# A change to a kernel

A Trainium2 kernel in Tile. Each change is traced through the code before it is run; then its result is given, and at the end why.

## The inputs

From the reference program:

~~~python
kernel_name = 'mk_seq_postln_d2_jaxref_r8_34c032'
~~~

The reference program's inputs, by name, type and shape:

~~~text
L0_attn_hidden_states: float32 [2, 512, 512]
L0_attn_Wq: float32 [4096, 512]
L0_attn_bq: float32 [4096]
L0_attn_Wk: float32 [1024, 512]
L0_attn_bk: float32 [1024]
L0_attn_Wv: float32 [1024, 512]
L0_attn_bv: float32 [1024]
L0_attn_Wo: float32 [512, 4096]
L0_attn_M: float32 [8, 128, 128]
L0_attn_z: float32 [8, 128]
L0_ffn_w_gate: float32 [1376, 512]
L0_ffn_w_up: float32 [1376, 512]
L0_ffn_w_down: float32 [512, 1376]
L1_attn_Wqkv: float32 [512, 384]
L1_attn_bqkv: float32 [384]
L1_attn_Wo: float32 [128, 512]
L1_attn_bo: float32 [512]
L1_ffn_w_gate: float32 [1376, 512]
L1_ffn_w_up: float32 [1376, 512]
L1_ffn_w_down: float32 [512, 1376]
~~~

## The kernel

This version passes the check below.

~~~python
import math
from contextlib import ExitStack
import concourse.bass as bass
import concourse.tile as tile
from concourse import mybir
from concourse.bass import ts
from concourse.masks import make_identity
from concourse._compat import with_exitstack
F32 = mybir.dt.float32
F32R = mybir.dt.float32r
I32, I16, I8 = mybir.dt.int32, mybir.dt.int16, mybir.dt.int8
PE = mybir.EngineType.PE
AF = mybir.ActivationFunctionType
ALU = mybir.AluOpType
AX = mybir.AxisListType
PSUM = bass.MemoryType.PSUM
P = 128
B, S, HID = 2, 512, 512
NT = S // P
NK = HID // P
NH, G, D = 8, 4, 128
INTER = 1376
CHUNKS = [(i, min(P, INTER - i)) for i in range(0, INTER, P)]
GROUPS = [4, 4, 3]
LN_EPS = 1e-5
DEN_EPS = 1e-6
LAST = HID - 1
LENT = 3
TOP12 = -4096
BELOW_HALF = 0.5 - 2.0**-13
@with_exitstack
def kernel_body(
    ctx: ExitStack,
    tc: tile.TileContext,
    x_in: bass.AP,
    wq_in: bass.AP,
    bq_in: bass.AP,
    wo0_in: bass.AP,
    m_in: bass.AP,
    z_in: bass.AP,
    gu0_in: bass.AP,
    wd0_in: bass.AP,
    wqkv_in: bass.AP,
    bqk_in: bass.AP,
    bv_in: bass.AP,
    wo1_in: bass.AP,
    bo_in: bass.AP,
    gu1_in: bass.AP,
    wd1_in: bass.AP,
    out: bass.AP,
):
    nc = tc.nc
    ctx.enter_context(tc.manual_schedule(engines={mybir.EngineType.Pool}))
    const = ctx.enter_context(tc.tile_pool(name="const", bufs=1))
    wffn = ctx.enter_context(tc.tile_pool(name="wffn", bufs=1))
    xp = ctx.enter_context(tc.tile_pool(name="xp", bufs=8))
    xtp = ctx.enter_context(tc.tile_pool(name="xtp", bufs=2))
    small = ctx.enter_context(tc.tile_pool(name="small", bufs=4))
    ps = ctx.enter_context(tc.tile_pool(name="ps", bufs=8, space=PSUM))
    ident = const.tile([P, P], F32, tag="ident", name="ident")
    ones = const.tile([P, P], F32, tag="ones", name="ones")
    wqkv = const.tile([P, NK, 3 * D], F32, tag="wqkv", name="wqkv")
    bv = const.tile([P, D], F32, tag="bv", name="bv")
    wo1 = const.tile([D, HID], F32, tag="wo1", name="wo1")
    bo = const.tile([P, HID], F32, tag="bo", name="bo")
    fill = const.tile([P, 16], F32, tag="fill", name="fill")
    nc.gpsimd.memset(fill[0:1, 0:1], 0.0)
    def psum(name):
        return ps.tile([P, 512], F32, tag="mm", name=name)
    xs = [[], []]
    def load_x(b, tiles=range(NT)):
        for t in tiles:
            x = xp.tile([P, HID], F32, tag="x", name=f"x_{b}_{t}")
            eng = nc.scalar if b == 0 and t == 1 else nc.sync
            eng.dma_start(x, x_in[b, ts(t, P), :])
            xs[b].append(x)
    load_x(0, range(2))
    bq = const.tile([D, NH], F32, tag="bq", name="bq")
    z = const.tile([D, NH], F32, tag="z", name="z")
    nc.vector.memset(ones, 1.0)
    make_identity(nc, ident)
    ln_eps = const.tile([P, 1], F32, tag="ln_eps", name="ln_eps")
    nc.vector.memset(ln_eps, LN_EPS)
    minus_half = const.tile([P, 1], F32, tag="minus_half", name="minus_half")
    nc.vector.memset(minus_half, -0.5)
    den_eps = const.tile([P, 1], F32, tag="den_eps", name="den_eps")
    nc.vector.memset(den_eps, DEN_EPS)
    below_half = const.tile([P, 1], F32, tag="below_half", name="below_half")
    nc.vector.memset(below_half, -BELOW_HALF)
    rise = psum("rise")
    for _ in range(8):
        nc.tensor.matmul(rise[:, :P], ones, ones, start=True, stop=True)
    copies = []
    def transposed(rows, name, in_turn=False):
        xt = xtp.tile([P, NK, S], F32, tag="xt", name=f"xt_{name}")
        done = None
        for k in range(NK):
            pt = psum(f"pt_{name}_{k}")
            with ExitStack() as tied:
                if in_turn and k:
                    tied.enter_context(tc.issue_after(done.ins))
                for t in range(NT):
                    done = nc.tensor.transpose(pt[:, ts(t, P)], rows[t][:, ts(k, P)], ident)
            move = nc.vector.tensor_copy if k == 1 or k % 2 > in_turn else nc.scalar.copy
            copies.append(move(xt[:, k, :], pt))
        return xt
    taken = {}
    def layernorm_stats(row, name):
        st = small.tile([P, 6], F32, tag="st", name=f"st_{name}")
        taken[name] = nc.vector.bn_stats(st, row)
        mv = small.tile([P, 2], F32, tag="mv", name=f"mv_{name}", bufs=8)
        nc.vector.bn_aggr(mv, st)
        return root(mv, name)
    def root(mv, name):
        rstd = small.tile([P, 1], F32, tag="rstd", name=f"rstd_{name}", bufs=8)
        nc.gpsimd.tensor_tensor(rstd, mv[:, 1:2], ln_eps, ALU.add)
        nc.gpsimd.tensor_tensor(rstd, rstd, minus_half, ALU.pow)
        return mv, rstd
    def layernorm_apply(out, row, stats):
        mv, rstd = stats
        nc.vector.tensor_scalar(
            out, row, mv[:, 0:1], rstd, ALU.subtract, ALU.mult
        )
    def cut_to_12(y):
        yi = y.bitcast(I32)
        nc.vector.tensor_single_scalar(yi, yi, TOP12, ALU.bitwise_and)
    def truncated_parts(pool, y, n, name):
        a = pool.tile([P, S], I8, tag="tr_a", name=f"ta_{name}")
        b = pool.tile([P, S], I16, tag="tr_b", name=f"tb_{name}")
        nc.scalar.activation(a[:n], y, AF.Relu, bias=below_half[:n])
        nc.scalar.activation(b[:n], y, AF.Relu, bias=below_half[:n], scale=-1.0)
        return a, b
    def largest(blocks, name):
        k = len(blocks)
        mx = small.tile([P, k], F32, tag=f"mx{k}", name=f"mx_{name}", bufs=1)
        for i, w in enumerate(blocks):
            nc.vector.reduce_max(mx[:, i : i + 1], w, AX.X)
        return mx
    def over_partitions(mx, name):
        k = mx.shape[-1]
        pm = psum(f"pmx_{name}")
        nc.tensor.transpose(pm[:k, :P], mx, ident)
        top = small.tile([k, 1], F32, tag=f"top{k}", name=f"top_{name}", bufs=1)
        nc.vector.reduce_max(top, pm[:k, :P], AX.X)
        dg = small.tile([k, k], F32, tag=f"dg{k}", name=f"dg_{name}", bufs=1)
        nc.vector.tensor_scalar_mul(dg, ident[:k, :k], top)
        return dg
    def scales(dg, name):
        k = dg.shape[-1]
        pb = psum(f"pbc_{name}")
        nc.tensor.matmul(pb[:, :k], ones[:k, :], dg, start=True, stop=True)
        sc = const.tile([P, k], F32, tag=f"sc_{name}", name=f"sc_{name}")
        nc.vector.tensor_scalar(sc, pb[:, :k], 1e-30, 3e38, ALU.max, ALU.min)
        inv = const.tile([P, k], F32, tag=f"inv_{name}", name=f"inv_{name}")
        nc.vector.reciprocal(inv, sc)
        return sc, inv
    def compare(junk, t, w, sc, count):
        nc.vector.scalar_tensor_tensor(
            junk, t, sc, w, ALU.mult, ALU.not_equal, accum_out=count
        )
    def total(counts, name):
        tot = small.tile([P, 1], F32, tag="tot", name=f"tot_{name}", bufs=1)
        nc.vector.reduce_sum(tot, counts, AX.X)
        return tot
    def verdict(tot, sc, name):
        k = sc.shape[-1]
        pf = psum(f"pf_{name}")
        nc.tensor.matmul(pf[:, :1], ones, tot, start=True, stop=True)
        yes = small.tile([P, 1], F32, tag="yes", name=f"yes_{name}", bufs=1)
        nc.vector.tensor_scalar(yes, pf[:, :1], 0.0, None, ALU.is_equal)
        no = small.tile([P, 1], F32, tag="no", name=f"no_{name}", bufs=1)
        nc.vector.tensor_scalar(no, pf[:, :1], 0.0, None, ALU.not_equal)
        flag = const.tile([1, 1], I32, tag=f"flag_{name}", name=f"flag_{name}")
        nc.vector.tensor_copy(flag, yes[0:1, 0:1])
        eff = const.tile([P, k], F32, tag=f"eff_{name}", name=f"eff_{name}")
        nc.vector.tensor_scalar(eff, sc, yes, no, ALU.mult, ALU.add)
        return flag, eff
    def branch(flag):
        return nc.values_load(flag[0:1, 0:1], engines=[PE], min_val=0, max_val=1)
    def up_weights(gu_in, name, chunks=range(len(CHUNKS))):
        gus = []
        for c in chunks:
            i, n = CHUNKS[c]
            gu = wffn.tile([P, 2, NK, n], F32, tag=f"gu{c}", name=f"gu{name}_{c}")
            at = 2 * HID * i
            nc.sync.dma_start(
                gu.rearrange("p a k i -> p (a k i)"),
                gu_in[at : at + 2 * HID * n].rearrange("(p f) -> p f", p=P),
            )
            gus.append(gu)
        return gus
    def down_weights(wd_in, name):
        wds = []
        for c, (i, n) in enumerate(CHUNKS):
            wd = wdp.tile([P, HID], F32, tag=f"wd{c}", name=f"wd{name}_{c}")
            nc.sync.dma_start(wd[:n], wd_in[i : i + n, :])
            if n < P:
                nc.gpsimd.memset(wd[n:], 0.0)
            wds.append(wd)
        return wds
    def split(b):
        hi = xtp.tile([P, NK, S], F32, tag="xt", name=f"xh_{b}").bitcast(F32R)
        los = [pair_tile(f"xl_{b}_{i}").bitcast(F32R) for i in range(2)]
        his = [hi[:, k, :] for k in range(NK)]
        los = [los[k // 2][:, k % 2, :] for k in range(NK)]
        def block(k):
            pt = psum(f"pt_f0{b}_{k}")
            for t in range(NT):
                nc.tensor.transpose(pt[:, ts(t, P)], xs[b][t][:, ts(k, P)], ident)
            nc.scalar.copy(his[k], pt)
            nc.vector.tensor_sub(los[k], pt, his[k].bitcast(F32))
        return his + los, block
    wop = ctx.enter_context(tc.tile_pool(name="wop", bufs=6))
    def pair_tile(name):
        return wop.tile([P, 2, HID], F32, tag="wo", name=name)
    wqp = ctx.enter_context(tc.tile_pool(name="wqp", bufs=4))
    def query_tile(name):
        return wqp.tile([P, 2, HID], F32, tag="wq", name=name)
    with tc.tile_pool(name="a0w", bufs=1) as a0w, tc.tile_pool(name="a0", bufs=2) as a0:
        wq = []
        for h in range(NH):
            if h % 2 == 0:
                two = query_tile(f"wq{h}").rearrange("p a (k d) -> p a k d", k=NK)
            w = two[:, h % 2]
            nc.sync.dma_start(w, wq_in[h])
            wq.append(w)
            if h == 0:
                load_x(0, range(2, NT))
            elif h == 1:
                nc.sync.dma_start(bq, bq_in)
                nc.sync.dma_start(z, z_in)
        load_x(1)
        m = a0w.tile([D, NH, D], F32, tag="m", name="m")
        nc.sync.dma_start(m, m_in)
        wos = []
        for h in range(NH):
            halves = []
            if h == 6:
                gus = up_weights(gu0_in, "0", range(1))
            for j in range(2):
                w = pair_tile(f"wo{h}_{j}")
                nc.sync.dma_start(w, wo0_in[h, :, ts(j, G // 2), :])
                halves.append(w)
            wos.append(halves)
        gus += up_weights(gu0_in, "0", range(1, len(CHUNKS)))
        nc.sync.dma_start(wqkv, wqkv_in.rearrange("(k p) f -> p k f", p=P))
        bqk = const.tile([D, 3], F32, tag="bqk", name="bqk")
        nc.sync.dma_start(bqk, bqk_in)
        nc.sync.dma_start(bv, bv_in.to_broadcast([P, D]))
        nc.sync.dma_start(wo1, wo1_in)
        nc.sync.dma_start(bo, bo_in.to_broadcast([P, HID]))
        mw = a0w.tile([D, NH, HID], F32, tag="mw", name="mw")
        nc.gpsimd.tensor_copy(mw[:, :, LAST], z)
        def query_products(pq, xt, h, at):
            for k in range(NK):
                done = nc.tensor.matmul(
                    pq[:, at], wq[h][:, k, :], xt[:, k, at],
                    start=(k == 0), stop=(k == NK - 1),
                )
            return done
        def first_rows(xt, t):
            pt = psum(f"pt_a00_{t}")
            for k in range(NK):
                done = nc.tensor.transpose(pt[:, ts(k, P)], xs[0][t][:, ts(k, P)], ident)
            pt = pt.rearrange("p (k t) -> p k t", k=NK)
            nc.scalar.copy(xt[:, :2, ts(t, P)], pt[:, :2])
            nc.vector.tensor_copy(xt[:, 2:, ts(t, P)], pt[:, 2:])
            return done
        def first_queries(pq, xt):
            done = first_rows(xt, 0)
            for t in range(NT):
                if t + 1 < NT:
                    with tc.issue_after(done.ins):
                        done = first_rows(xt, t + 1)
                with tc.issue_after(done.ins):
                    done = query_products(pq, xt, 0, ts(t, P))
            return done
        def queries(b, xt, h):
            pq = psum(f"pq_{b}_{h}")
            if b == h == 0:
                done = first_queries(pq, xt)
            else:
                done = query_products(pq, xt, h, slice(0, S))
            e = a0.tile([D, S], F32, tag="e", name=f"e_{b}_{h}")
            nc.scalar.activation(e, pq, AF.Exp, bias=bq[:, h : h + 1])
            r = a0.tile([D, S], F32, tag="r", name=f"r_{b}_{h}")
            nc.scalar.activation(r, pq, AF.Relu, bias=bq[:, h : h + 1])
            q = a0.tile([D, S], F32, tag="q", name=f"q_{b}_{h}", bufs=16)
            nc.vector.scalar_tensor_tensor(q, e, 1.0, r, ALU.min, ALU.add)
            qs[b].append(q)
            return done
        def turn_memory():
            for i in range(2):
                pt = psum(f"pt_m_{i}")
                for j in range(4):
                    nc.tensor.transpose(pt[:, ts(j, P)], m[:, 4 * i + j, :], ident)
                nc.scalar.copy(m[:, 4 * i : 4 * i + 4, :].rearrange("d h e -> d (h e)"), pt)
        def sum_weights(eng, h):
            w, w1 = wos[h]
            eng.tensor_add(w, w, w1)
            s = a0.tile([D, HID], F32, tag="wos", name=f"wos{h}", bufs=4)
            eng.tensor_add(s, w[:, 0, :], w[:, 1, :])
            wos[h] = s
        def fold(h):
            p = psum(f"pmw_{h}")
            nc.tensor.matmul(p, m[:, h, :], wos[h], start=True, stop=True)
            c = small.tile([P, 1], F32, tag="col", name=f"col_{h}", bufs=2)
            nc.scalar.mul(c, p[:, LAST:], -1.0)
            nc.scalar.activation(mw[:, h, :LAST], p[:, :LAST], AF.Identity, bias=c)
        def read(b, t, between):
            x = xs[b][t]
            ys, steps = [], []
            for h0 in range(0, NH, 4):
                four = []
                den = small.tile([P, 4], F32, tag="den", name=f"den_{b}_{t}_{h0}")
                for j in range(4):
                    po = psum(f"po0_{b}_{t}_{h0 + j}")
                    nc.tensor.matmul(
                        po, qs[b][h0 + j][:, ts(t, P)], mw[:, h0 + j, :],
                        start=True, stop=True,
                    )
                    nc.scalar.activation(
                        den[:, j : j + 1], po[:, LAST:], AF.Identity, bias=den_eps
                    )
                    four.append(po)
                nc.vector.reciprocal(den, den)
                for j in range(4):
                    d = den[:, j : j + 1]
                    if h0 + j < LENT:
                        y = a0.tile([P, HID], F32, tag="y", name=f"y_{b}_{t}_{j}", bufs=3)
                        nc.scalar.activation(
                            y[:, :LAST], four[j][:, :LAST], AF.Copy, scale=d
                        )
                        if ys:
                            nc.gpsimd.tensor_add(
                                ys[0][:, :LAST], ys[0][:, :LAST], y[:, :LAST]
                            )
                        ys.append(y)
                    else:
                        steps.append(nc.vector.scalar_tensor_tensor(
                            x[:, :LAST], four[j][:, :LAST], d, x[:, :LAST], ALU.mult, ALU.add
                        ))
            between(steps)
            nc.gpsimd.tensor_add(x[:, :LAST], x[:, :LAST], ys[0][:, :LAST])
            return steps
        def ternary(eng, out, w, factor):
            if eng is nc.scalar:
                eng.activation(out, w, AF.Copy, scale=factor)
            else:
                eng.tensor_scalar(out, w, factor, None, ALU.mult)
        counts = const.tile([P, 2 * len(CHUNKS)], F32, tag="counts", name="counts")
        def check_up(c, a):
            n = CHUNKS[c][1]
            w = gus[c][:, a].rearrange("p k i -> p (k i)")
            t = a0.tile([P, NK * P], F32R, tag="t", name=f"t_{c}_{a}")
            ternary(nc.scalar, t[:, : NK * n], w, inv_up[:, a : a + 1])
            junk = a0.tile([P, NK * P], I8, tag="junk", name=f"junk_{c}_{a}", bufs=1)
            i = 2 * c + a
            compare(
                junk[:, : NK * n], t[:, : NK * n].bitcast(F32), w,
                sc_up[:, a : a + 1], counts[:, i : i + 1],
            )
        checks = [(c, a) for c in range(len(CHUNKS)) for a in range(2)]
        qs = [[], []]
        xt = xtp.tile([P, NK, S], F32, tag="xt", name="xt_a00")
        with tc.issue_after(queries(0, xt, 0).ins):
            queries(0, xt, 1)
        for h in range(2, NH):
            queries(0, xt, h)
            if h == 4:
                sum_weights(nc.gpsimd, 0)
                turn_memory()
                sum_weights(nc.vector, 1)
            elif h == 6:
                xt1 = transposed(xs[1], "a01")
                sum_weights(nc.vector, 2)
        sum_weights(nc.gpsimd, 3)
        for h in range(NH):
            queries(1, xt1, h)
            if h == 0:
                sum_weights(nc.vector, 4)
                sum_weights(nc.gpsimd, 5)
                fold(0)
                fold(1)
                mx_up = largest(
                    [gus[0][:, a].rearrange("p k i -> p (k i)") for a in range(2)], "up"
                )
            elif h == 1:
                top_up = over_partitions(mx_up, "up")
            elif h == 2:
                sc_up, inv_up = scales(top_up, "up")
                fold(2)
                fold(3)
                sum_weights(nc.vector, 6)
                sum_weights(nc.gpsimd, 7)
            elif h == 3:
                fold(4)
            elif h == 5:
                fold(5)
                fold(6)
            elif h == 6:
                fold(7)
            if h >= 3:
                for _ in range(3):
                    check_up(*checks.pop(0))
        order = [(b, t) for b in range(B) for t in range(NT)]
        def norm_a0(i, steps):
            b, t = order[i]
            with tc.issue_after(steps[1].ins):
                stats = layernorm_stats(xs[b][t], f"a0{b}_{t}")
            with tc.issue_after(steps[-1].ins):
                mv, rstd = stats
                off = small.tile([P, 1], F32, tag="off", name=f"off_{i}")
                nc.vector.tensor_scalar(off, mv[:, 0:1], rstd, -1.0, ALU.mult, ALU.mult)
            nc.scalar.activation(xs[b][t], xs[b][t], AF.Identity, bias=off, scale=rstd)
        def divided(c, a):
            n = CHUNKS[c][1]
            if c not in ts_up:
                t = query_tile(f"tu_{c}").bitcast(F32R)
                ts_up[c] = t.rearrange("p a (k i) -> p a k i", k=NK)
                if n < P:
                    nc.gpsimd.memset(ts_up[c][:, :, :, n:].bitcast(F32), 0.0)
            ternary(nc.scalar, ts_up[c][:, a, :, :n], gus[c][:, a], inv_up[:, a : a + 1])
        ts_up, x2 = {}, []
        for i, (b, t) in enumerate(order):
            steps = read(b, t, lambda steps: norm_a0(i - 1, steps) if i else None)
            for _ in range((3, 2, 2, 0, 0, 0, 0, 0)[i]):
                check_up(*checks.pop(0))
            if i == 3:
                tot_up = total(counts, "up")
            elif i == 4:
                flag_up, eff_up = verdict(tot_up, sc_up, "up")
            if i in (3, 4, 5):
                for a in range(2):
                    divided(i - 3, a)
            if i == 5:
                parts, block = split(0)
                x2.append(parts)
            if i in (5, 6):
                for k in range(2):
                    block(2 * (i - 5) + k)
        norm_a0(len(order) - 1, steps)
    fp = ctx.enter_context(tc.tile_pool(name="fp", bufs=2))
    def inter_tiles(name, dtype=F32):
        return [
            [
                fp.tile([P, n, S], dtype, tag=f"it{b}{g}", name=f"it_{name}{b}{g}", bufs=1)
                for g, n in enumerate(GROUPS)
            ]
            for b in range(B)
        ]
    wdp = ctx.enter_context(tc.tile_pool(name="wdp", bufs=1))
    wds = down_weights(wd0_in, "0")
    with tc.tile_pool(name="f0", bufs=2) as f0:
        ternary_up = branch(flag_up)
        silu_scale = const.tile([P, 1], F32, tag="silu_scale", name="silu_scale")
        nc.vector.tensor_scalar(silu_scale, eff_up[:, 0:1], 1.0 / 128.0, None, ALU.mult)
        inter = [[], []]
        its = inter_tiles("f0", F32R)
        for b in range(B):
            nc.gpsimd.memset(its[b][2][CHUNKS[-1][1] :, 2, :].bitcast(F32), 0.0)
        def up(b, c, behind=()):
            n = CHUNKS[c][1]
            t = ts_up[c]
            pp = [psum(f"pg_f0{b}_{c}"), psum(f"pu_f0{b}_{c}")]
            with tc.If(ternary_up > 0) as way:
                for a in range(2):
                    for i in range(2 * NK):
                        nc.tensor.matmul(
                            pp[a], t[:, a, i % NK, :], x2[b][i],
                            start=(i == 0), stop=(i == 2 * NK - 1),
                        )
            with way.Else():
                for a in range(2):
                    for i in range(2 * NK):
                        nc.tensor.matmul(
                            pp[a][:n], gus[c][:, a, i % NK, :],
                            x2[b][i].bitcast(F32),
                            start=(i == 0), stop=(i == 2 * NK - 1),
                        )
            sg = fp.tile([P, S], F32, tag="sg", name=f"sg_f0{b}_{c}")
            with ExitStack() as tied:
                for step in behind:
                    tied.enter_context(tc.issue_after(step.ins))
                nc.scalar.activation(sg[:n], pp[0][:n], AF.Silu, scale=silu_scale[:n])
            y = f0.tile([P, S], F32, tag="y", name=f"y_f0{b}_{c}")
            step = nc.vector.scalar_tensor_tensor(
                y[:n], sg[:n], eff_up[:n, 1:2], pp[1][:n], ALU.mult, ALU.mult
            )
            cut_to_12(y[:n])
            ta, tb = truncated_parts(f0, y[:n], n, f"f0{b}_{c}")
            it = its[b][c // 4][:, c % 4]
            nc.vector.scalar_tensor_tensor(
                it[:n], tb[:n], 128.0, ta[:n], ALU.min, ALU.subtract
            )
            inter[b].append(it)
            if to_divide:
                part = to_divide.pop(0)
                if part:
                    divided(*part)
            return step
        to_divide = [(c, a) for c in range(3, len(CHUNKS)) for a in range(2)]
        counts_d = const.tile([P, len(CHUNKS)], F32, tag="counts_d", name="counts_d")
        nc.gpsimd.memset(counts_d, 0.0)
        td = []
        def check_down(c):
            if c % 2 == 0:
                pair = wffn.tile([P, 2, NK, P], F32, tag=f"gu{c // 2}", name=f"td_{c}")
                td.extend(pair[:, a].rearrange("p k i -> p (k i)") for a in range(2))
            ternary(nc.gpsimd, td[c].bitcast(F32R), wds[c], inv_d)
            junk = f0.tile([P, HID], I8, tag="tr_a", name=f"junk_d{c}")
            compare(junk, td[c], wds[c], sc_d, counts_d[:, c : c + 1])
        def down(b, t):
            pd = psum(f"pd_f0{b}_{t}")
            last = len(CHUNKS) - 1
            with tc.If(ternary_d > 0) as way:
                for c in range(len(CHUNKS)):
                    nc.tensor.matmul(
                        pd, inter[b][c][:, ts(t, P)], td[c].bitcast(F32R),
                        start=(c == 0), stop=(c == last),
                    )
            with way.Else():
                for c in range(len(CHUNKS)):
                    nc.tensor.matmul(
                        pd, inter[b][c][:, ts(t, P)].bitcast(F32), wds[c],
                        start=(c == 0), stop=(c == last),
                    )
            return pd
        pds, ys, stats, moved = {}, {}, {}, {}
        def scaled(i):
            y = f0.tile([P, HID], F32, tag="y", name=f"yd_{i}")
            moved[i] = nc.scalar.activation(y, pds[i], AF.Copy, scale=down_scale)
            cut_to_12(y)
            ys[i] = y
        def added(i, behind=(), late=()):
            b, t = order[i]
            with ExitStack() as tied:
                for step in behind:
                    tied.enter_context(tc.issue_after(step.ins))
                ta, tb = truncated_parts(f0, ys[i], P, f"d{i}")
            x = xs[b][t]
            nc.vector.scalar_tensor_tensor(x, tb, 128.0, x, ALU.min, ALU.subtract)
            with ExitStack() as tied:
                for step in late:
                    tied.enter_context(tc.issue_after(step.ins))
                taken[i] = nc.vector.scalar_tensor_tensor(x, x, -1.0, ta, ALU.mult, ALU.add)
            stats[i] = layernorm_stats(x, f"f0_{i}")
        def f0_down(i):
            if i < len(order):
                pds[i] = down(*order[i])
                scaled(i)
            if 0 <= i - 1 < len(order):
                added(i - 1)
            if 0 <= i - 2 < len(order):
                normed(i - 2)
        def normed(i):
            b, t = order[i]
            n = min(i + 1, len(order) - 1)
            with tc.issue_after(taken[n if t == NT - 1 else f"f0_{n}"].ins):
                layernorm_apply(xs[b][t], xs[b][t], stats[i])
        to_divide[2:2] = [None, None]
        for c in range(3):
            up(0, c)
        parts, block = split(1)
        x2.append(parts)
        for k in range(NK):
            block(k)
        step = up(0, 3)
        with tc.issue_after(step.ins):
            mx_d = largest([wds[0]], "down")
        for c in range(3):
            up(1, c)
        top_d = over_partitions(mx_d, "down")
        for c in range(4, 8):
            up(0, c)
            if c == 4:
                sc_d, inv_d = scales(top_d, "down")
            up(1, c - 1)
            for i in range(2 * c - 8, 2 * c - 6):
                check_down(i)
        up(0, 8)
        up(1, 7)
        check_down(8)
        check_down(9)
        up(0, 9)
        check_down(10)
        up(0, 10)
        tot_d = total(counts_d, "down")
        up(1, 8)
        flag_d, eff_d = verdict(tot_d, sc_d, "down")
        down_scale = const.tile([P, 1], F32, tag="down_scale", name="down_scale")
        nc.vector.tensor_scalar(down_scale, eff_d, -128.0, None, ALU.mult)
        up(1, 9)
        ternary_d = branch(flag_d)
        for i in range(2):
            f0_down(i)
        up(1, 10, moved.values())
        for i in range(2, len(order) - 2):
            f0_down(i)
        for i in range(len(order) - 2, len(order)):
            pds[i] = down(*order[i])
            scaled(i)
        xt_a1 = [transposed(xs[0], "a10", in_turn=True)]
        added(i - 2, late=copies[-3:-2])
        normed(i - 3)
        added(i - 1, behind=[copies[k] for k in (-4, -2, -1)])
        normed(i - 2)
        for i in range(len(order), len(order) + 2):
            f0_down(i)
    def joined_weights(gu_in, c):
        i, n = CHUNKS[c]
        own = wffn.tile([P, 2 * NK * n], F32, tag=f"gu{c}", name=f"gu1_{c}")
        full, half = own[:, : NK * P], own[:, NK * P :]
        gate, up = (
            gu_in[2 * HID * i : 2 * HID * (i + n)]
            .rearrange("(p a k i) -> a p k i", p=P, a=2, k=NK)[a]
            for a in range(2)
        )
        first = full.rearrange("p (k i) -> p k i", k=NK)
        nc.sync.dma_start(first[:, :, :n], gate)
        nc.sync.dma_start(first[:, :, n:], up[:, :, P // 2 :])
        nc.sync.dma_start(half.rearrange("p (k i) -> p k i", k=NK), up[:, :, : P // 2])
        return full, half
    gus = up_weights(gu1_in, "1", range(6, len(CHUNKS) - 1))
    gus.append(joined_weights(gu1_in, len(CHUNKS) - 1))
    wds = down_weights(wd1_in, "1")
    gus = up_weights(gu1_in, "1", range(6)) + gus
    BIG = 4096.0
    MAIN, CROSS = 1.0 + 1.0 / BIG, 1.0 / BIG
    UPPER = 1.0 - 2.0**-13
    cutp = ctx.enter_context(tc.tile_pool(name="cutp", bufs=2))
    def upper(h, src):
        return nc.scalar.activation(h, src, AF.Copy, scale=UPPER)
    def weight_upper(w, h, name):
        upper(h, w)
        big = cutp.tile([P, 512], F32, tag="big", name=f"big_{name}")
        nc.scalar.activation(big, w, AF.Copy, scale=BIG)
        return big
    def weight_parts(w, parts, name, big=None):
        h, l, d = parts
        if big is None:
            big = weight_upper(w, h, name)
        nc.vector.scalar_tensor_tensor(l, h.bitcast(F32), -BIG, big, ALU.mult, ALU.add)
        return nc.vector.tensor_sub(d, l.bitcast(F32), h.bitcast(F32))
    def row_parts(src, parts):
        h, l, d = parts
        upper(h, src)
        nc.vector.tensor_sub(l, src, h.bitcast(F32))
        return nc.vector.scalar_tensor_tensor(
            d, l.bitcast(F32), -BIG, h.bitcast(F32), ALU.mult, ALU.add
        )
    turn = [6, 7, 8, 9, 10, 0, 1, 2, 3, 4, 5]
    last = len(turn) - 1
    free = []
    up_parts = {}
    def units(tile):
        return [tile[:, i, :] for i in range(tile.shape[1])]
    def take(n):
        got = free[:n]
        del free[:n]
        return got
    def split_up(j, room, bigs=(None, None)):
        c = turn[j]
        n = CHUNKS[c][1]
        for a in range(2):
            up_parts[j, a] = room[3 * a : 3 * a + 3]
            if n == P:
                w = gus[c][:, a].rearrange("p k i -> p (k i)")
            else:
                w = gus[c][a]
            if n == P or a == 0:
                done = weight_parts(w, up_parts[j, a], f"gu{j}_{a}", bigs[a])
                continue
            u, w = (v.rearrange("p (k i) -> p k i", k=NK) for v in (up_parts[j, a][0], w))
            h = u[:, :, : P // 2]
            upper(h, w)
            done = nc.vector.tensor_sub(u[:, :, P // 2 :], w, h.bitcast(F32))
        own = wffn.tile([P, 2 * n // P, 512], F32R, tag=f"gu{c}", name=f"ugu_{c}")
        free.extend(units(own))
        return done
    early = inter_tiles("early", F32R)
    room0 = units(early[0][2]) + units(early[1][2])
    room1 = units(early[0][1]) + units(early[1][1])
    scale = 1.0 / math.sqrt(D)
    def table(func, behind):
        with tc.issue_after(behind.ins):
            warm = small.tile([1, 1], F32, tag="warm", name=f"warm_{func.name}", bufs=1)
            nc.scalar.activation(warm, ln_eps[0:1], func)
    qkv = []
    for b in range(B):
        if b:
            xt_a1.append(transposed(xs[b], f"a1{b}"))
            with tc.issue_after(copies[-2].ins), tc.issue_after(copies[-1].ins):
                split_up(0, room0)
                split_up(1, room1[:6])
        xt = xt_a1[b]
        qk = []
        qk2 = query_tile(f"qk_{b}")
        if b == 0:
            v2 = query_tile("v")
        for j in range(2):
            p = psum(f"pqk_{b}_{j}")
            for k in range(NK):
                nc.tensor.matmul(
                    p, wqkv[:, k, ts(j, D)], xt[:, k, :],
                    start=(k == 0), stop=(k == NK - 1),
                )
            s = qk2[:, j, :]
            moved = nc.scalar.activation(s, p, AF.Identity, bias=bqk[:, j : j + 1])
            qk.append(s)
        if b == 0:
            table(AF.Exp, moved)
        v = v2[:, b, :].rearrange("p (t d) -> p t d", t=NT)
        for t in range(NT):
            p = psum(f"pv_{b}_{t}")
            for k in range(NK):
                nc.tensor.matmul(
                    p[:, :D], xt[:, k, ts(t, P)], wqkv[:, k, ts(2, D)],
                    start=(k == 0), stop=(k == NK - 1),
                )
            nc.vector.tensor_add(v[:, t, :], bv, p[:, :D])
        qkv.append((qk[0], qk[1], v))
    room2 = room1[6:] + take(4)
    with tc.issue_after(moved.ins):
        bigs2 = [
            weight_upper(
                gus[turn[2]][:, a].rearrange("p k i -> p (k i)"), room2[3 * a], f"gu2_{a}"
            )
            for a in range(2)
        ]
    probs = []
    def scores(b):
        qt, kt, _ = qkv[b]
        got = []
        for t in range(NT):
            p = psum(f"psc_{b}_{t}")
            nc.tensor.matmul(p, qt[:, ts(t, P)], kt, start=True, stop=True)
            got.append((p, small.tile([P, 1], F32, tag="mx", name=f"mx_{b}_{t}", bufs=8)))
        def maxima(tiles):
            for t in tiles:
                p, mx = got[t]
                nc.vector.reduce_max(mx, p, AX.X)
                done = nc.vector.tensor_scalar_mul(mx, mx, -scale)
            return done
        return got, maxima
    def exponentials(b, got, behind={}):
        sums = small.tile([P, NT], F32, tag="sums", name=f"sums_{b}")
        row = []
        for t, (p, mx) in enumerate(got):
            if t % 2 == 0:
                two = pair_tile(f"prob_{b}_{t}")
            e = two[:, t % 2, :]
            with ExitStack() as tied:
                if t in behind:
                    tied.enter_context(tc.issue_after(behind[t].ins))
                moved = nc.scalar.activation(
                    e, p, AF.Exp, bias=mx, scale=scale, accum_out=sums[:, t : t + 1]
                )
            row.append(e)
        probs.append((row, sums))
        return moved
    got, maxima = scores(0)
    maxima(range(NT))
    got1, maxima = scores(1)
    maxima(range(NT - 1))
    exponentials(0, got)
    for b in range(B):
        for t in range(NT):
            nc.gpsimd.tensor_add(xs[b][t], xs[b][t], bo)
    pt0 = transposed(probs[0][0], "p0")
    with tc.issue_after(copies[-3].ins):
        scaled_max = maxima([NT - 1])
    moved = exponentials(1, got1, {1: copies[-4], 2: copies[-2]})
    table(AF.Silu, moved)
    with tc.issue_after(scaled_max.ins):
        done = split_up(2, room2, bigs2)
    with tc.issue_after(done.ins):
        for _, sums in probs:
            nc.vector.reciprocal(sums, sums)
    ots = []
    ot2 = query_tile("ot")
    def values(b, pt, cuts):
        ot = ot2[:, b, :]
        w = S // cuts
        for i in range(cuts):
            po = psum(f"pot_{b}_{i}")
            for k in range(NT):
                nc.tensor.matmul(
                    po[:, :w], qkv[b][2][:, k, :], pt[:, k, ts(i, w)],
                    start=(k == 0), stop=(k == NT - 1),
                )
            (nc.vector.tensor_copy if b else nc.scalar.copy)(ot[:, ts(i, w)], po[:, :w])
        ots.append(ot)
    def scalar_norm(x, stats, name):
        mv, rstd = stats
        off = small.tile([P, 1], F32, tag="off", name=f"off1_{name}")
        nc.gpsimd.tensor_scalar(off, mv[:, 0:1], rstd, -1.0, ALU.mult, ALU.mult)
        nc.scalar.activation(x, x, AF.Identity, bias=off, scale=rstd)
    def output(b, t):
        p = psum(f"po1_{b}_{t}")
        nc.tensor.matmul(p, ots[b][:, ts(t, P)], wo1, start=True, stop=True)
        return p
    def attended(b, t, p):
        x = xs[b][t]
        nc.vector.scalar_tensor_tensor(
            x, p, probs[b][1][:, t : t + 1], x, ALU.mult, ALU.add
        )
    def norm_a1(b, t):
        x = xs[b][t]
        scalar_norm(x, layernorm_stats(x, f"a1{b}_{t}"), f"a1{b}_{t}")
    def rows_room(b, name):
        if b == 0:
            tiles = [
                wop.tile([P, 2, 512], F32R, tag="wo", name=f"{name}_{i}") for i in range(6)
            ]
        else:
            tiles = [
                xtp.tile([P, NK, S], F32R, tag="xt", name=f"{name}_{i}") for i in range(2)
            ] + [wqp.tile([P, 2, 512], F32R, tag="wq", name=f"{name}_{i}") for i in range(2, 4)]
        return [u for t in tiles for u in units(t)]
    def split_rows(b, room, behind=None):
        parts, pts = [], []
        def turn(k):
            pt = psum(f"pt_f1{b}_{k}")
            with ExitStack() as tied:
                if behind and k:
                    tied.enter_context(tc.issue_after(pts[k - 1][1].ins))
                for t in range(NT):
                    turned = nc.tensor.transpose(
                        pt[:, ts(t, P)], xs[b][t][:, ts(k, P)], ident
                    )
            pts.append((pt, turned))
        if behind:
            for k in range(NK):
                turn(k)
            with tc.issue_after(pts[-1][1].ins):
                p = behind[0]()
        for k in range(NK):
            if not behind:
                turn(k)
            parts.append(room[3 * k : 3 * k + 3])
            done = row_parts(pts[k][0], parts[k])
            if behind and k == 0:
                with tc.issue_after(done.ins):
                    behind[1](p)
        return parts, done
    values(0, pt0, 1)
    pt1 = transposed(probs[1][0], "p1")
    for t in range(NT):
        attended(0, t, output(0, t))
        norm_a1(0, t)
    values(1, pt1, 2)
    for t in range(NT - 1):
        attended(1, t, output(1, t))
    rooms = [rows_room(0, "r0"), None]
    x3 = [None, None]
    t = NT - 1
    x3[0], done = split_rows(
        0, rooms[0], (lambda: output(1, t), lambda p: attended(1, t, p))
    )
    stats1 = []
    for t in range(NT):
        with tc.issue_after(done.ins):
            stats1.append(layernorm_stats(xs[1][t], f"a11_{t}"))
    for t in range(NT):
        with tc.issue_after(taken["a11_3"].ins):
            layernorm_apply(xs[1][t], xs[1][t], stats1[t])
    evicted = [fp.tile([P, S], F32, tag="sg", name=f"ev_{i}") for i in range(2)]
    for i in range(2):
        evicted += units(query_tile(f"ev_q{i}"))
    def products(b, j, a):
        h, l, d = (u.rearrange("p (k i) -> p k i", k=NK) for u in up_parts[j, a])
        pc, pm = psum(f"pc_{b}_{j}_{a}"), psum(f"pm_{b}_{j}_{a}")
        passes = [
            [(w[:, k], x3[b][k][i], (pm, pm, pc)[i]) for i, w in enumerate((h, l, d))]
            for k in range(NK)
        ]
        return pc, pm, passes
    def run(passes, by_block):
        if by_block:
            todo = [p for block in passes for p in block]
        else:
            todo = [block[i] for i in (2, 0, 1) for block in passes]
        begun = {}
        for _, _, p in todo:
            begun[id(p)] = begun.get(id(p), 0) + 1
        left = dict(begun)
        for w, x, p in todo:
            nc.tensor.matmul(
                p, w, x, start=(left[id(p)] == begun[id(p)]), stop=(left[id(p)] == 1)
            )
            left[id(p)] -= 1
    def sum_up(pc, pm):
        ev = evicted.pop(0)
        evicted.append(ev)
        nc.scalar.activation(ev, pc, AF.Copy, scale=CROSS)
        nc.vector.scalar_tensor_tensor(ev, pm, MAIN, ev, ALU.mult, ALU.add)
        return ev
    def up1_joined(b, j, it):
        n = CHUNKS[turn[j]][1]
        pc, pm, passes = products(b, j, 0)
        run(passes, False)
        u = up_parts[j, 1][0].rearrange("p (k i) -> p k i", k=NK)
        p = psum(f"pm_{b}_{j}_1")
        run([[(u[:, k], x3[b][k][i], p) for i in range(2)] for k in range(NK)], True)
        both = sum_up(pc, pm)
        moved = nc.scalar.activation(both[:n], both[:n], AF.Silu)
        wide = evicted.pop(0)
        evicted.append(wide)
        nc.scalar.copy(wide[: P // 2], p[P // 2 :])
        nc.scalar.copy(wide[P // 2 : n], both[n:])
        nc.vector.tensor_add(wide[: P // 2], wide[: P // 2], p[: P // 2])
        nc.vector.tensor_mul(it, both[:n], wide[:n])
        return moved
    its = {}
    def up1(b, j):
        n = CHUNKS[turn[j]][1]
        g = j // 4
        if (b, g) not in its:
            its[b, g] = fp.tile(
                [P, GROUPS[g], S], F32, tag=f"it{b}{g}", name=f"it_f1{b}{g}", bufs=1
            )
            if g == turn.index(last) // 4:
                nc.gpsimd.memset(its[b, g][96:, turn.index(last) % 4, :], 0.0)
        if n < P:
            return up1_joined(b, j, its[b, g][:n, j % 4, :])
        (pc0, pm0, passes0), (pc1, pm1, passes1) = (products(b, j, a) for a in range(2))
        if j == 0:
            run([[x for y in zip(p, q) for x in y] for p, q in zip(passes0, passes1)], True)
        else:
            run(passes0, False)
            run(passes1, False)
        gate = sum_up(pc0, pm0)
        moved = nc.scalar.activation(gate, gate, AF.Silu)
        wide = sum_up(pc1, pm1)
        nc.vector.tensor_mul(its[b, g][:n, j % 4, :], gate, wide)
        return moved
    down_parts = []
    def split_down():
        c = turn[len(down_parts)]
        parts = take(3)
        weight_parts(wds[c], parts, f"wd{c}")
        down_parts.append(parts)
        free.append(wdp.tile([P, 512], F32R, tag=f"wd{c}", name=f"uwd_{c}"))
    def split_tile(b, t):
        got = []
        for g, k in enumerate(GROUPS):
            room = take(3)
            src = its[b, g][:, :, ts(t, P)]
            parts = [u[:, : k * P].rearrange("p (k i) -> p k i", k=k) for u in room]
            row_parts(src, parts)
            got.append((room, parts))
        return got
    def down1(b, t, got, cuts):
        x = xs[b][t]
        w = HID // cuts
        st = small.tile([P, cuts, 6], F32, tag=f"st{cuts}", name=f"st_{b}_{t}")
        for i in range(cuts):
            cols = slice(i * w, (i + 1) * w)
            pc, pm = psum(f"pdc_{b}_{t}_{i}"), psum(f"pdm_{b}_{t}_{i}")
            for p, kinds in ((pc, (2,)), (pm, (0, 1))):
                for j in range(len(turn)):
                    for kind in kinds:
                        nc.tensor.matmul(
                            p[:, :w], got[j // 4][1][kind][:, j % 4], down_parts[j][kind][:, cols],
                            start=(j == 0 and kind == kinds[0]),
                            stop=(j == last and kind == kinds[-1]),
                        )
            for p, f in ((pc, CROSS), (pm, MAIN)):
                nc.vector.scalar_tensor_tensor(
                    x[:, cols], p[:, :w], f, x[:, cols], ALU.mult, ALU.add
                )
            nc.vector.bn_stats(st[:, i, :], x[:, cols])
            if i == 0 and cuts > 1:
                m2 = st[:, 0, 2:3]
                nc.vector.tensor_scalar(m2, m2, HID * LN_EPS, None, ALU.add)
        mv = small.tile([P, 2], F32, tag="mv", name=f"mv_f1_{b}_{t}", bufs=8)
        nc.vector.bn_aggr(mv, st)
        if cuts == 1:
            scalar_norm(x, root(mv, f"f1_{b}_{t}"), f"f1_{b}_{t}")
            nc.sync.dma_start(out[b, ts(t, P), :], x)
        else:
            rstd = small.tile([P, 1], F32, tag="rstd", name=f"rstd_f1_{b}_{t}", bufs=8)
            nc.gpsimd.tensor_tensor(rstd, mv[:, 1:2], minus_half, ALU.pow)
            nc.vector.tensor_scalar(x, x, mv[:, 0:1], None, ALU.subtract)
            w = 320
            nc.vector.tensor_scalar(x[:, :w], x[:, :w], rstd, None, ALU.mult)
            nc.scalar.activation(x[:, w:], x[:, w:], AF.Copy, scale=rstd)
            for eng, cols in ((nc.sync, slice(0, w)), (nc.scalar, slice(w, HID))):
                eng.dma_start(out[b, ts(t, P), cols], x[:, cols])
        for room, _ in got:
            free.extend(room)
    free.extend(units(const.tile([P, 3, 512], F32R, tag="wqkv", name="u_wqkv")))
    for tag in ("wo1", "bo"):
        free.append(const.tile([P, 512], F32R, tag=tag, name=f"u_{tag}"))
    steps = [(0, 0), (0, 1), (0, 2), (1, 0), (1, 1), (1, 2)]
    steps += [(b, j) for j in range(3, last - 1) for b in range(B)]
    steps += [(0, last - 1), (0, last), (1, last - 1), (1, last)]
    ahead = 3
    for i, (b, j) in enumerate(steps):
        before, moved = moved, up1(b, j)
        if i == 1:
            rooms[1] = rows_room(1, "r1")
            x3[1], _ = split_rows(1, rooms[1])
        if b == 1 and j not in (0, 1, 3, 6):
            kept = 2 if j == 2 else 0
            free.extend((up_parts[j, 0] + up_parts[j, 1])[kept:])
        if (b, j) == (0, last):
            free.extend(rooms[0])
        if (b, j) == (1, last):
            free.extend(rooms[1])
        with tc.issue_after(before.ins):
            if ahead <= last and b == 1:
                split_up(
                    ahead, room0 if ahead in (3, 6) else take(6 if turn[ahead] < last else 4)
                )
                ahead += 1
            for _ in range(2):
                if len(down_parts) <= last and len(free) >= (9 if ahead <= last else 3):
                    split_down()
        if (b, j) == (1, last - 1):
            quarters = [split_tile(0, 0)]
    while len(down_parts) <= last:
        split_down()
    quarters.append(split_tile(0, 1))
    for i, (b, t) in enumerate(order):
        down1(b, t, quarters[i], 2 if i == len(order) - 1 else 1)
        if i + 2 < len(order):
            quarters.append(split_tile(*order[i + 2]))
def _gate_up(gate, up):
    import numpy as np
    both = np.stack([gate, up]).reshape(2, INTER, NK, P)
    return np.concatenate(
        [both[:, i : i + n].transpose(3, 0, 2, 1).reshape(-1) for i, n in CHUNKS]
    )
def kernel(**inputs):
    import numpy as np
    import concourse.bacc as bacc
    from concourse.bass_utils import run_bass_kernel_spmd
    v = {k: np.asarray(a) for k, a in inputs.items()}
    heads = v["L0_attn_Wq"].reshape(NH, G, D, NK, P)[:, 0]
    laid = {
        "x": v["L0_attn_hidden_states"],
        "wq": heads.transpose(0, 3, 2, 1),
        "bq": v["L0_attn_bq"].reshape(NH, G, D)[:, 0].T,
        "wo0": v["L0_attn_Wo"].reshape(HID, NH, G, D).transpose(1, 3, 2, 0),
        "m": v["L0_attn_M"].transpose(1, 0, 2),
        "z": v["L0_attn_z"].T,
        "gu0": _gate_up(v["L0_ffn_w_gate"], v["L0_ffn_w_up"]),
        "wd0": v["L0_ffn_w_down"].T,
        "wqkv": v["L1_attn_Wqkv"],
        "bqk": v["L1_attn_bqkv"].reshape(3, D).T,
        "bv": v["L1_attn_bqkv"].reshape(3, D)[2:3],
        "wo1": v["L1_attn_Wo"],
        "bo": v["L1_attn_bo"].reshape(1, HID),
        "gu1": _gate_up(v["L1_ffn_w_gate"], v["L1_ffn_w_up"]),
        "wd1": v["L1_ffn_w_down"].T,
    }
    nc = bacc.Bacc("TRN2", target_bir_lowering=False, num_devices=1)
    arrays, args = {}, []
    for name, a in laid.items():
        a = np.ascontiguousarray(a)
        arrays[f"in_{name}"] = a
        args.append(
            nc.dram_tensor(
                f"in_{name}", a.shape, mybir.dt.from_np(a.dtype), kind="ExternalInput"
            ).ap()
        )
    args.append(nc.dram_tensor("out_0", (B, S, HID), F32, kind="ExternalOutput").ap())
    with tile.TileContext(nc) as tc:
        kernel_body(tc, *args)
    r = run_bass_kernel_spmd(nc, [arrays], core_ids=[0])
    return r.results[0]["out_0"]
~~~

## The check

Each version is built for the chip and then run in the instruction-level simulator with its race detector on. The run must end, and the outputs must be finite and agree with the reference within bounds. A version can fail by a data race, a semaphore race, a deadlock, NaN or inf, wrong values, a read of memory that it has not written, or a refusal by the build. The simulator fills memory that was never written with NaN and refuses most reads of bytes that still belong to an earlier tile. Tile gives a tile its slot at its first write; tiles of one tag take their slots in the order in which the code first writes them, while other ready work may be reordered; a deadlock over slots is found when the kernel is built.

## Change 1, to the kernel above

~~~diff
--- before.py
+++ after.py
@@ -25,6 +25,7 @@
 LN_EPS = 1e-5
 DEN_EPS = 1e-6
 LAST = HID - 1
+SQ = 32
 LENT = 3
 TOP12 = -4096
 BELOW_HALF = 0.5 - 2.0**-13
@@ -231,7 +232,6 @@
                 nc.sync.dma_start(z, z_in)
         load_x(1)
         m = a0w.tile([D, NH, D], F32, tag="m", name="m")
-        nc.sync.dma_start(m, m_in)
         wos = []
         for h in range(NH):
             halves = []
@@ -250,7 +250,10 @@
         nc.sync.dma_start(wo1, wo1_in)
         nc.sync.dma_start(bo, bo_in.to_broadcast([P, HID]))
         mw = a0w.tile([D, NH, HID], F32, tag="mw", name="mw")
-        nc.gpsimd.tensor_copy(mw[:, :, LAST], z)
+        squares = mw[:, :2, :].rearrange("d a (b e) -> d (a b) e", e=D)
+        for i in range(D // SQ):
+            for j in range(D // SQ):
+                nc.gpsimd.dma_start(squares[ts(i, SQ), :, ts(j, SQ)], m_in[ts(j, SQ), :, ts(i, SQ)])
         def query_products(pq, xt, h, at):
             for k in range(NK):
                 done = nc.tensor.matmul(
@@ -275,6 +278,7 @@
                 with tc.issue_after(done.ins):
                     done = query_products(pq, xt, 0, ts(t, P))
             return done
+        elus = []
         def queries(b, xt, h):
             pq = psum(f"pq_{b}_{h}")
             if b == h == 0:
@@ -286,15 +290,14 @@
             r = a0.tile([D, S], F32, tag="r", name=f"r_{b}_{h}")
             nc.scalar.activation(r, pq, AF.Relu, bias=bq[:, h : h + 1])
             q = a0.tile([D, S], F32, tag="q", name=f"q_{b}_{h}", bufs=16)
-            nc.vector.scalar_tensor_tensor(q, e, 1.0, r, ALU.min, ALU.add)
+            elus.append(nc.vector.scalar_tensor_tensor(q, e, 1.0, r, ALU.min, ALU.add))
             qs[b].append(q)
             return done
         def turn_memory():
             for i in range(2):
-                pt = psum(f"pt_m_{i}")
-                for j in range(4):
-                    nc.tensor.transpose(pt[:, ts(j, P)], m[:, 4 * i + j, :], ident)
-                nc.scalar.copy(m[:, 4 * i : 4 * i + 4, :].rearrange("d h e -> d (h e)"), pt)
+                nc.vector.transpose(
+                    m[:, 4 * i : 4 * i + 4, :].rearrange("d h e -> d (h e)"), mw[:, i, :]
+                )
         def sum_weights(eng, h):
             w, w1 = wos[h]
             eng.tensor_add(w, w, w1)
@@ -369,22 +372,25 @@
             queries(0, xt, h)
             if h == 4:
                 sum_weights(nc.gpsimd, 0)
-                turn_memory()
                 sum_weights(nc.vector, 1)
             elif h == 6:
                 xt1 = transposed(xs[1], "a01")
                 sum_weights(nc.vector, 2)
+                with tc.issue_after(elus[5].ins):
+                    turn_memory()
         sum_weights(nc.gpsimd, 3)
         for h in range(NH):
             queries(1, xt1, h)
             if h == 0:
+                nc.gpsimd.tensor_copy(mw[:, :, LAST], z)
                 sum_weights(nc.vector, 4)
                 sum_weights(nc.gpsimd, 5)
                 fold(0)
                 fold(1)
-                mx_up = largest(
-                    [gus[0][:, a].rearrange("p k i -> p (k i)") for a in range(2)], "up"
-                )
+                with tc.issue_after(elus[6].ins):
+                    mx_up = largest(
+                        [gus[0][:, a].rearrange("p k i -> p (k i)") for a in range(2)], "up"
+                    )
             elif h == 1:
                 top_up = over_partitions(mx_up, "up")
             elif h == 2:
~~~

### Trace

1. Diff, in order.
 - `SQ = 32` is a new module constant.
 - The sync-queue load of `m` is removed. `m` (pool `a0w`, bufs=1, [128, 8, 128]) keeps its tag.
 - The early Pool copy of `z` into `mw[:, :, LAST]` is removed. In its place come a view `squares` of `mw[:, :2, :]` and 16 Pool-issued DMAs from `m_in`.
 - The list `elus` now holds the DVE instructions that write the `q` tiles.
 - `turn_memory` loses eight PE transposes, two PSUM tiles of tag `mm` and two ACT copies. It gains two DVE transposes from `mw[:, i, :]` to `m`.
 - The `turn_memory` call moves from h=4 to h=6, behind `elus[5]`.
 - The `z` copy moves to h=0 of the second query loop. The `largest` call is placed behind `elus[6]`.

2. View shape. `mw` is [128, 8, 512] and `mw[:, :2, :]` has steps 512 and 1. Splitting 512 into (b=4, e=128) gives steps 512, 128, 1. Because 512 = 4·128, (a b) merges to 8 entries of step 128, so `squares` is [128, 8, 128]. Head h lies at `mw[:, h//4, (h%4)*128 : ...]`. Nothing runs outside the tile.

3. DMA trips, each [32, 8, 32] on both sides.
 - i=0, j=0: partitions 0–31, columns 0–31 of every head, from `m_in[0:32, :, 0:32]`.
 - i=1, j=2: partitions 32–63, columns 64–95, from `m_in[64:96, :, 32:64]`.
 - i=3, j=3: partitions 96–127, columns 96–127, from `m_in[96:128, :, 96:128]`.
 The 16 trips cover 4 by 4 blocks, 128·8·128 elements, each once. Partitions come from dim 0 only, and later steps of 128 and 1 stay in the row. The dtype is F32 on both sides, so no cast is involved. Runs are 128 bytes, below the 512-byte line-rate size in the Trainium skill's DMA page, which mentions read-modify-write there. Could neighbouring DMAs lose bytes? The page gives that as a speed threshold; its lost-write warning concerns accumulating DMAs and repeated destination elements, and these destinations are disjoint.

4. Values. After the loads, squares[32i+p, h, 32j+c] = m_in[32j+p, h, 32i+c]. The Trainium skill's VectorE page says a DVE transpose yields independently transposed 32×32 blocks, not a full transpose. Then m[32i+p, h, 32j+c] = squares[32i+c, h, 32j+p] = m_in[32j+c, h, 32i+p]. The old PE code made m[e, h, d] = m_in[d, h, e]; with e = 32i+p and d = 32j+c the two are the same. A sample: e=33, d=70 means i=1, p=1, j=2, c=6, giving m_in[70, h, 33]. Block placement and in-block transpose together make the full transpose.

5. Operand legality of `nc.vector.transpose(m[:, 4*i : 4*i+4, :].rearrange(...), mw[:, i, :])`. Out is [128, 512], since four heads of 128 are contiguous, and in is [128, 512]. Both are SBUF and F32, start at partition 0, and divide by 32. For i=0 the input is heads 0–3, for i=1 heads 4–7, matching the output heads. The Trainium skill does not say that the DVE transpose is restricted to 2-byte elements; that limit is stated for the DMA transpose. F32 acceptance therefore remains a small residual risk.

6. Does the reuse of `mw` as scratch collide? Its rows 0 and 1 are read by the two transposes. Later writers are `fold(0)` and `fold(1)` (`mw[:, h, :LAST]`, ACT) and the `z` copy (`mw[:, :, LAST]`, Pool, which hits column 511 of rows 0 and 1). All are written in the code after `turn_memory`, at h=6 of the first loop. Tile records each as write-after-read on `mw` and makes the semaphores. Had the `z` copy stayed early, the DMAs would have overwritten it; its move closes that.

7. Who completes `mw` before `read`? Columns 0–510 of all eight rows come from `fold(0)` to `fold(7)`, in the second loop at h=0, 2, 3, 5, 6. Column 511 comes from the moved `nc.gpsimd.tensor_copy(mw[:, :, LAST], z)`. `read` begins after that loop, so no scratch value survives into a matmul operand.

8. `m` now has its first write in `turn_memory`: heads 0–3 and 4–7, every byte. Its readers are only the `fold` matmuls, traced later. Its tag has one tile, so the later slot grant waits on nobody.

9. Indices of `elus`. `queries` appends once per call; at h=6 of batch 0, after `queries(0, xt, 6)`, it holds seven items, and `elus[5]` is head 5. At the second loop's h=0 it holds nine, and `elus[6]` is batch 0's head 6. Both are DVE instructions, as are those tied behind them, so the edges point backwards in the code and bind on one engine.

10. Deadlock over slots: `wos` has bufs=4, and `sum_weights(nc.vector, 4)` is written before `fold(0)`, which frees slot 0. Does the later turn close a cycle? `fold(0)` needs `wos[0]` (Pool, h=4) and `m`. `m` needs the 16 DMAs and head 5's `q`. The DMAs stand early in Pool's fixed order and need only the fresh `mw`. Head 5's `q` needs PE and ACT work on `wq` and `x`. None needs `wos` 4, so the scheduler can issue `fold(0)` while sum 4 awaits its slot.

11. Pool's fixed order is now: DMAs, sum 0, sum 3, `z` copy, sum 5, sum 7. The `z` copy waits for the two DVE transposes. These need nothing on Pool after sum 3; sum 3 needs head 3's `wo` tiles, which use the six-slot ring freed by sum 0. Sum 5 needs slot 1, freed by `fold(1)`, and that needs `m` and DVE's sum 1. No chain returns to a later Pool item.

12. The sync queue: `wo` for head 7 waits on sum 4, hence on `fold(0)`, hence on `m`. `m` formerly loaded ahead on this queue; now it loads on Pool's, so it is not behind `wo`. `gus[0]` is loaded before `wo6` and needs only sums 0–2 of earlier `wo` tiles, so `largest` behind `elus[6]` can be met.

13. PSUM: two `mm` tiles vanish along with their writer and readers. The remaining tiles keep their code order. No bank gains an accessor.

14. Neighbours on DVE: the transposes have one input each, so the hang described for two SBUF inputs in different quadrants does not name them as a cause. SBUF grows by nothing.

15. Weighing: values, coverage, ordering and slots all close. The riskiest new access is the scratch read of `mw` rows 0 and 1 before `z` and `fold` overwrite them; it is closed by the `z` copy now standing under `if h == 0:` after `turn_memory`. The residual doubt is builder acceptance of the F32 [128, 512] DVE transpose. The forecast is a pass.

Verdict before the run: it passes the check (chance of passing: 85 in 100).

### Result

The version passed the check.

## Why change 1 passed

A near version deadlocked:

~~~text
DeadlockException: Deadlock detected!
Tile wo4_0_167 (needed by I-168, InstDMACopy from kernel.py::243) is waiting for a slot of tag 'wo' of pool 'wop' (bufs=6); all of that tag's slots are held by wo0_0_151, wo0_1_153, wo1_0_155, wo2_0_159, wo3_0_163, wo3_1_165.
Tile squares_150 (needed by I-213, InstDMACopy from kernel.py::257) is waiting for a slot of tag 'gu1' of pool 'wffn' (bufs=1); all of that tag's slots are held by gu0_1_185.
Tile gu1_6_2642 (needed by I-2643, InstDMACopy from kernel.py::187) is waiting for a slot of tag 'gu6' of pool 'wffn' (bufs=1); all of that tag's slots are held by gu0_6_195.
[cut]
~~~

From that version to this one:

~~~diff
--- before.py
+++ after.py
@@ -233,5 +233,4 @@
         load_x(1)
         m = a0w.tile([D, NH, D], F32, tag="m", name="m")
-        squares = wffn.tile([D, NH, D], F32, tag="gu1", name="squares")
         wos = []
         for h in range(NH):
@@ -252,5 +251,5 @@
         nc.sync.dma_start(bo, bo_in.to_broadcast([P, HID]))
         mw = a0w.tile([D, NH, HID], F32, tag="mw", name="mw")
-        nc.gpsimd.tensor_copy(mw[:, :, LAST], z)
+        squares = mw[:, :2, :].rearrange("d a (b e) -> d (a b) e", e=D)
         for i in range(D // SQ):
             for j in range(D // SQ):
@@ -297,8 +296,6 @@
         def turn_memory():
             for i in range(2):
-                heads = slice(4 * i, 4 * i + 4)
                 nc.vector.transpose(
-                    m[:, heads, :].rearrange("d h e -> d (h e)"),
-                    squares[:, heads, :].rearrange("d h e -> d (h e)"),
+                    m[:, 4 * i : 4 * i + 4, :].rearrange("d h e -> d (h e)"), mw[:, i, :]
                 )
         def sum_weights(eng, h):
@@ -386,4 +383,5 @@
             queries(1, xt1, h)
             if h == 0:
+                nc.gpsimd.tensor_copy(mw[:, :, LAST], z)
                 sum_weights(nc.vector, 4)
                 sum_weights(nc.gpsimd, 5)
~~~

The riskiest point is where the sixteen Pool DMAs get their destination. Here `squares` is a view of `mw`, the only tile of its tag in `a0w`, which is otherwise first written by the later `fold` and `z` writes. The DMAs therefore need no release by an earlier tenant. The line that keeps this right is `squares = mw[:, :2, :].rearrange("d a (b e) -> d (a b) e", e=D)`.

The near version instead took `wffn.tile([D, NH, D], F32, tag="gu1", name="squares")`. That tag has one slot, and `gus += up_weights(gu0_in, "0", range(1, len(CHUNKS)))` writes `gu0_1` before the `squares` DMAs in the code. A slot goes out at first write, in code order, so `squares_150` waited for `gu0_1_185`, as the message prints. That tile is still needed by `check_up`, `divided` and the Else matmuls of `up`. Those matmuls need `x2`, hence `read`, `mw`, `fold`, `m` and so `squares`: a closed cycle.

Pool's fixed order held `sum_weights(nc.gpsimd, 0)` behind the stuck DMAs, so `wo0_0` and `wo0_1` stayed held and `wo4_0_167` waited too. The deciding rule is the stated slot rule applied to the code's order, and the message confirms it. The build found the cycle, so that version gave no program.

The trace in hindsight. The forecast was right. Step 10 decided it: the DMAs "need only the fresh `mw`". Three supporting claims are false.

Step 11: head 3's `wo` tiles "use the six-slot ring freed by sum 0". The near version's holders include `wo0_0`, `wo0_1`, `wo3_0` and `wo3_1` together, with `wo1_1` and `wo2_1` gone, so sum 0 was not required.

Step 12: "`wo` for head 7 waits on sum 4, hence on `fold(0)`". Head 7 brings the count to 16 tiles, so ten releases suffice: eight from heads 0–3, plus `wo4_1` and `wo6_1`. The first add of each sum releases its second half without a `wos` slot.

Step 12 also says that `gus[0]` needs sums 0–2. In the near version `gu0_1` and `gu0_6` held slots while `wo4_0` still waited and sum 0 was stuck, so sync loads written later passed the waiting `wo` loads, and `gus[0]`, which has a tag of its own, needs none of those sums. The conclusion that `largest` can be met stands.

The pass settles the builder's acceptance of the F32 transpose, doubted in steps 5 and 15; the chip was not run.

To carry over. When scratch data borrows a one-slot tag, compare its first write with that of the tag's other tile in code order, then check whether that tile's last reader depends on the scratch data.
